# Graph message passing with top-32 features, then slice attention, 12500 nodes

A Trainium2 kernel in raw Bass, and a series of changes to it. Each change is traced through the code, then its result is given.

The kernel works in three phases of raw engine blocks, with every cross-engine order inside a block given by a semaphore count. The first phase plans which edge tiles each of the 98 node tiles needs, folds small weights together, and normalises, projects and sparsifies `x`, storing each message row as three bf16 parts. In the second phase `pool` gathers message rows into the 16 slots of `gathered`, `sp` turns landings into `messages_in`, and the tensor engine sums them per node tile with one-hot matmuls while `used` paces the ring. The vector and scalar engines normalise the sums and form softmax slice weights, and the tensor engine accumulates the tokens in PSUM. The third phase runs attention over the tokens and writes `out`, tile by tile.

## The inputs

The reference program's inputs, by name, type and shape:

~~~text
x: float32 [12500, 256]
src: int32 [200000]
dst: int32 [200000]
L0_gnn_W_self: float32 [256, 256]
L0_gnn_W_neigh: float32 [256, 256]
L0_ffn_W_fx: float32 [256, 512]
L0_ffn_b_fx: float32 [512]
L0_ffn_W_x: float32 [256, 512]
L0_ffn_b_x: float32 [512]
L0_ffn_W_slice: float32 [64, 64]
L0_ffn_b_slice: float32 [64]
L0_ffn_W_q: float32 [64, 64]
L0_ffn_W_k: float32 [64, 64]
L0_ffn_W_v: float32 [64, 64]
L0_ffn_W_out: float32 [512, 256]
L0_ffn_b_out: float32 [256]
L0_ffn_temperature: float32 [1, 8, 1, 1]
~~~

## The kernel

This version passes the check below. Parts that the changes do not touch are left out, as marked.

~~~python
from contextlib import ExitStack
import concourse.bass as bass
import numpy as np
from concourse import mybir
P = 128
N = 12500
D = 256
E = 200000
TOPK = 32
H = 8
DH = 64
G = 64
HG = H * G
TN = -(-N // P)
LAST = N - (TN - 1) * P
TE = -(-E // P)
CH = -(-TE // P)
FULL_E = E // P
LEFT_E = E - FULL_E * P
FULL_CH = FULL_E // P
LEFT_CH = FULL_E - FULL_CH * P
RING = 16
AHEAD = 32
EPS = 1e-5
TAKEN = -3.0e38
FAR = float(1 << 20)
MAXE = 4096.0
XCH = 14
# ... lines 29 to 40 left out
    def slot(self, m):
        return self.at % m
# ... lines 43 to 55 left out
def build(nc, x, src, dst, w_self, w_neigh, w_fx, b_fx, w_x, b_x, w_slice, b_slice, w_q, w_k, w_v, w_out, b_out,
          temperature, out):
    f32, bf16, i32 = mybir.dt.float32, mybir.dt.bfloat16, mybir.dt.int32
    ALU, ACT, AX = mybir.AluOpType, mybir.ActivationFunctionType, mybir.AxisListType
    messages = nc.dram_tensor("messages", [TN * P, 3 * D], bf16, kind="Internal").ap()
    weights_t = nc.dram_tensor("weights_t", [TN, P, HG], f32, kind="Internal").ap()
    plan_dram = nc.dram_tensor("plan_dram", [TN + 1, 4], i32, kind="Internal").ap()
    whole = ExitStack()
    def keeper(stack):
        return (lambda name, shape, dt: stack.enter_context(nc.sbuf_tensor(name, shape, dt)),
                lambda name: stack.enter_context(nc.psum_tensor(name, [P, 512], f32)),
                lambda name: stack.enter_context(nc.semaphore(name)))
# ... lines 68 to 80 left out
    norm_sum = sb("norm_sum", [P, HG], f32)
    def x_tile(t):
        return x_all[:, bass.ds(t.i, 1), :].rearrange("p o d -> p (o d)")
    with ExitStack() as one:
# ... lines 85 to 142 left out
        FIRST, LOOP, LOOP_END, END = -3, 3, TN - 3, TN
        TOPS = 8
        block = one.enter_context(nc.Block())
        @block.sync
        def _(sp):
            sp.wait_ge(pads_set, 3)
            for rows, ints in ((dst, dst_int), (src, src_int)):
                sp.dma_start(ints[:, 0:FULL_CH, :],
                             rows[0:FULL_CH * P * P].rearrange("(c p n) -> p c n", p=P, n=P)).then_inc(edges_in, 16)
                sp.dma_start(ints[0:LEFT_CH, FULL_CH, :],
                             rows[FULL_CH * P * P:FULL_E * P].rearrange("(p n) -> p n", n=P)).then_inc(edges_in, 16)
                sp.dma_start(ints[LEFT_CH:LEFT_CH + 1, FULL_CH, 0:LEFT_E],
                             rows[FULL_E * P:E].rearrange("(p n) -> p n", p=1)).then_inc(edges_in, 16)
            sp.dma_start(wx[:, :, :], w_x.rearrange("(c p) n -> p c n", p=P)).then_inc(weights_in, 16)
            sp.dma_start(ws_pair[0:G, 0:G], w_slice).then_inc(weights_in, 16)
            sp.dma_start(ws_pair[G:P, G:P], w_slice).then_inc(weights_in, 16)
            with nc.allow_non_contiguous_dma(reason="512 single values, once"):
                sp.dma_start(bx_cols[:, :], b_x.rearrange("(c p) -> p c", p=P)).then_inc(weights_in, 16)
            sp.dma_start(bs_row[:, :], b_slice.rearrange("(o n) -> o n", o=1).broadcast_to([P, G])).then_inc(weights_in, 16)
            sp.dma_start(temp[:, :], temperature.rearrange("a h b c -> a (h b c)").broadcast_to([P, H])).then_inc(weights_in, 16)
            sp.dma_start(w_both[:, :, 0:D], w_self.rearrange("(c p) n -> p c n", p=P)).then_inc(weights_in, 16)
            sp.dma_start(w_both[:, :, D:2 * D], w_neigh.rearrange("(c p) n -> p c n", p=P)).then_inc(weights_in, 16)
            for a in range(0, TN - 1, XCH):
                b = min(a + XCH, TN - 1)
                sp.dma_start(x_all[:, a:b, :], x[a * P:b * P, :].rearrange("(t p) d -> p t d", p=P)).then_inc(x_in, 16)
            sp.dma_start(x_all[0:LAST, TN - 1, :], x[(TN - 1) * P:N, :]).then_inc(x_in, 16)
            sp.wait_ge(prep, 25)
            sp.dma_start(plan_dram, plan_i[0:TN + 1, :]).then_inc(plan_out, 16)
            sp.wait_ge(plan_out, 16)
            sp.dma_start(plan[:, :], plan_dram.rearrange("t f -> (t f)").rearrange("(o n) -> o n", o=1)).then_inc(plan_in, 16)
            def store(t):
                sp.wait_ge(part3, t.i + 1)
                sp.dma_start(messages[bass.ds(t.i * P, P), :], parts[:, t.slot(2), :]).then_inc(stored[t.slot(2)], 16)
            sweep(sp, 0, 0, TN, TN - 1, 2, store)
            sp.wait_ge(plan_in, 16)
            for s in stored:
                sp.wait_ge(s, 16 * (TN // 2))
        @block.gpsimd
        def _(pool):
            nc.gpsimd.iota(win_int[:, :], pattern=[[P, TN + 1]], base=0, channel_multiplier=0).then_inc(tables_made, 1)
            nc.gpsimd.iota(edge_int[:, :], pattern=[[P, CH]], base=1, channel_multiplier=1).then_inc(tables_made, 1)
            nc.gpsimd.iota(node_int[:, :], pattern=[[1, P]], base=0, channel_multiplier=0).then_inc(tables_made, 1)
            pool.wait_ge(consts_made, 3)
            nc.gpsimd.affine_select(out=ident[:, :], in_=ident[:, :], compare_op=ALU.not_equal, fill=1.0, base=0,
                                    pattern=[[-1, P]], channel_multiplier=1).then_inc(tables_made, 1)
            nc.gpsimd.affine_select(out=earlier[:, :], in_=earlier[:, :], compare_op=ALU.is_ge, fill=1.0, base=0,
                                    pattern=[[-1, P]], channel_multiplier=1).then_inc(tables_made, 1)
            def split(it):
                t = it.back(1)
                if not t.exists():
                    return
                s = t.slot(2)
                pool.wait_ge(part1, t.i + 1)
                wait(pool, part3, t.i - 1)
                nc.gpsimd.tensor_tensor(rest[:, s, :], sparse[:, s, :], parts[:, s, 0:D], ALU.subtract).then_inc(rest1, 1)
                pool.wait_ge(part2, t.i + 1)
                nc.gpsimd.tensor_tensor(parts[:, s, 2 * D:3 * D], rest[:, s, :], parts[:, s, D:2 * D],
                                        ALU.subtract).then_inc(part3, 1)
            sweep(pool, FIRST, LOOP, LOOP_END, END, 2, split)
        @block.scalar
        def _(act):
            nc.scalar.preload_act_table(ACT.Sqrt)
            for n in range(8):
                full = n % 4 < 3
                cols_of = src_cols if n < 4 else dst_cols
                width = 4 * P if full else (CH - 12) * P
                act.wait_ge(prep_pe, n + 1)
                nc.scalar.copy(cols_of[:, (n % 4) * 4 * P:(n % 4) * 4 * P + width],
                               ps_t[n % 2][:, 0:width]).then_inc(prep_act, 1)
            act.wait_ge(prep_pe, 9)
            nc.scalar.copy(wx_t[:, 0:2, :], ps_w[0][:, :].rearrange("p (a k) -> p a k", a=2)).then_inc(prep_act, 1)
            act.wait_ge(prep_pe, 10)
            nc.scalar.copy(wx_t[:, 2:4, :], ps_w[1][:, :].rearrange("p (a k) -> p a k", a=2)).then_inc(prep_act, 1)
            act.wait_ge(consts_made, 4)
            def step(it):
                t = it.back(-3)
                if t.exists():
                    s = t.slot(2)
                    act.wait_ge(means_made, t.i + 1)
                    wait(act, rstd_made, t.i - 1)
                    nc.scalar.activation(std[:, s:s + 1], mv[:, s, 1:2], ACT.Sqrt, bias=eps[:, :]).then_inc(std_made, 1)
                t = it.back(-2)
                if t.exists():
                    s = t.slot(2)
                    act.wait_ge(shift_made, t.i + 1)
                    wait(act, xt_done, t.i - 1)
                    nc.scalar.activation(xn[:, s, :], x_tile(t), ACT.Identity, bias=shift[:, s:s + 1],
                                         scale=rstd[:, s:s + 1]).then_inc(xn_done, 1)
                    act.wait_ge(xt_done, t.i + 1)
                    wait(act, h_done, t.i - 1)
                    nc.scalar.copy(xn_t[:, s, :, :].rearrange("p a b -> p (a b)"), ps_t[s][:, 0:D]).then_inc(xt_kept, 1)
                t = it.back(1)
                if t.exists():
                    s = t.slot(2)
                    act.wait_ge(sparse_done, t.i + 1)
                    wait(act, stored[s], t.round(2) * 16)
                    nc.scalar.copy(parts[:, s, 0:D], sparse[:, s, :]).then_inc(part1, 1)
                t = it.back(-1)
                if t.exists():
                    s = t.slot(2)
                    act.wait_ge(h_done, t.i + 1)
                    wait(act, sparse_done, t.i - 1)
                    nc.scalar.copy(neigh[:, s, :], ps_h[s][:, D:2 * D]).then_inc(neigh_kept, 1)
                t = it.back(1)
                if t.exists():
                    s = t.slot(2)
                    act.wait_ge(rest1, t.i + 1)
                    nc.scalar.copy(parts[:, s, D:2 * D], rest[:, s, :]).then_inc(part2, 1)
            sweep(act, FIRST, LOOP, LOOP_END, END, 2, step)
        @block.vector
        def _(dve):
# ... lines 254 to 257 left out
            nc.vector.memset(ident[:, :], 0.0).then_inc(consts_made, 1)
            nc.vector.memset(earlier[:, :], 0.0).then_inc(consts_made, 1)
            nc.vector.memset(ones[:, :], 1.0).then_inc(consts_made, 1)
            nc.vector.memset(eps[:, :], EPS).then_inc(consts_made, 1)
            nc.vector.memset(plan_f[:, :], 1.0)
            dve.wait_ge(tables_made, 3)
            nc.vector.tensor_copy(window[:, :], win_int[:, :])
            nc.vector.tensor_scalar(minus_window[:, :], win_int[:, :], -1.0, None, ALU.mult)
            nc.vector.tensor_copy(edge_no[:, :], edge_int[:, :])
            nc.vector.tensor_copy(node_row[:, :], node_int[:, :])
# ... lines 268 to 274 left out
            dve.wait_ge(prep, 5)
            nc.vector.tensor_tensor(tail_f[:, :], tail_f[:, :], dst_f[:, FULL_CH, :], ALU.add).then_inc(prep, 1)
            dve.wait_ge(prep, 6)
            nc.vector.tensor_reduce(dmin[:, FULL_CH:CH], tail_f[:, :], AX.X, ALU.min).then_inc(prep, 1)
# ... lines 279 to 291 left out
            nc.vector.tensor_reduce(last_part[:, :], starts[:, :, :], AX.X, ALU.max).then_inc(prep, 1)
            nc.vector.tensor_scalar(edge_no[:, :], edge_no[:, :], -1.0, MAXE, ALU.mult, ALU.add).then_inc(prep, 1)
            dve.wait_ge(prep, 13)
            nc.vector.tensor_tensor(needed[:, :, :], needed[:, :, :], per_edge_tile(edge_no), ALU.mult).then_inc(prep, 1)
            dve.wait_ge(prep, 14)
            nc.vector.tensor_reduce(first_part[:, :], needed[:, :, :], AX.X, ALU.max).then_inc(prep, 1)
            dve.wait_ge(prep_pe, 11)
            nc.vector.tensor_reduce(cols[0:TN, 0:2], ps_p[0][0:TN, 0:2 * P].rearrange("t (a p) -> t a p", a=2), AX.X,
                                    ALU.max).then_inc(prep, 1)
            dve.wait_ge(prep, 16)
            nc.vector.tensor_scalar(cols[0:TN, 2:3], cols[0:TN, 0:1], 1.0, None, ALU.min).then_inc(prep, 1)
            nc.vector.tensor_scalar(cols[0:TN, 3:4], cols[0:TN, 1:2], -1.0, MAXE - 1.0, ALU.mult, ALU.add).then_inc(prep, 1)
            dve.wait_ge(prep, 18)
            nc.vector.tensor_tensor(plan_f[0:TN, 0:1], cols[0:TN, 2:3], cols[0:TN, 3:4], ALU.mult).then_inc(prep, 1)
            dve.wait_ge(prep, 19)
            nc.vector.tensor_tensor(cols[0:TN, 4:5], cols[0:TN, 0:1], plan_f[0:TN, 0:1], ALU.subtract).then_inc(prep, 1)
            dve.wait_ge(prep, 20)
            nc.vector.tensor_scalar(plan_f[0:TN, 1:2], cols[0:TN, 4:5], 1.0, None, ALU.max).then_inc(prep, 1)
            dve.wait_ge(prep_pe, 12)
            nc.vector.tensor_copy(plan_f[0:TN + 1, 2:3], ps_p[1][0:TN + 1, 0:1]).then_inc(prep, 1)
            nc.vector.tensor_scalar(plan_f[0:TN + 1, 3:4], ps_p[1][0:TN + 1, 0:1], float(AHEAD - 1), None,
                                    ALU.add).then_inc(prep, 1)
            dve.wait_ge(prep, 23)
            nc.vector.tensor_copy(plan_i[0:TN + 1, :], plan_f[0:TN + 1, :]).then_inc(prep, 1)
            dve.wait_ge(prep, 24)
            nc.vector.tensor_scalar(plan_i[0:TN + 1, 3:4], plan_i[0:TN + 1, 3:4], AHEAD.bit_length() - 1, None,
                                    ALU.arith_shift_right).then_inc(prep, 1)
            dve.wait_ge(weights_in, 128)
            nc.vector.tensor_scalar(temp[:, :], temp[:, :], 0.1, 5.0, ALU.max, ALU.min).then_inc(prep, 1)
            nc.vector.tensor_copy(bx_wide[:, :, :],
                                  bx_cols[:, :].rearrange("p (c o) -> p c o", o=1).broadcast_to([P, 4, P])).then_inc(prep, 1)
            dve.wait_ge(prep, 27)
            nc.vector.reciprocal(rtemp[:, :], temp[:, :]).then_inc(prep, 1)
            dve.wait_ge(prep, 28)
            by_head = rtemp[:, :].rearrange("p (h o) -> p h o", o=1).broadcast_to([P, H, G])
            for c in range(2):
                dve.wait_ge(prep_pe, 13 + c)
                nc.vector.tensor_tensor(w_logit[:, c, :].rearrange("p (h g) -> p h g", h=H),
                                        ps_w[c][:, :].rearrange("p (h g) -> p h g", h=H), by_head,
                                        ALU.mult).then_inc(prep, 1)
            dve.wait_ge(prep_pe, 15)
            b_heads = b_logit[:, :].rearrange("p (h g) -> p h g", h=H)
            nc.vector.tensor_tensor(b_heads, ps_p[0][:, :].rearrange("p (h g) -> p h g", h=H),
                                    bs_row[:, :].rearrange("p (o g) -> p o g", o=1).broadcast_to([P, H, G]),
                                    ALU.add).then_inc(prep, 1)
            dve.wait_ge(prep, 31)
            nc.vector.tensor_tensor(b_heads, b_heads, by_head, ALU.mult).then_inc(prep, 1)
            dve.wait_ge(x_in, 16 * (-(-(TN - 1) // XCH) + 1))
            def means(t):
                s = t.slot(2)
                nc.vector.bn_stats(stats[:, s, :], x_tile(t)).then_inc(stats_made, 1)
                dve.wait_ge(stats_made, t.i + 1)
                wait(dve, std_made, t.i - 1)
                dve.nop(nofuse=True)
                nc.vector.bn_aggr(mv[:, s, :], stats[:, s, :]).then_inc(means_made, 1)
            def shifts(t):
                s = t.slot(2)
                dve.wait_ge(std_made, t.i + 1)
                wait(dve, xn_done, t.i - 1)
                nc.vector.reciprocal(rstd[:, s:s + 1], std[:, s:s + 1]).then_inc(rstd_made, 1)
                dve.wait_ge(rstd_made, t.i + 1)
                nc.vector.tensor_scalar(shift[:, s:s + 1], mv[:, s, 0:1], rstd[:, s:s + 1], -1.0, ALU.mult,
                                        ALU.mult).then_inc(shift_made, 1)
            def top(t):
                s, done = t.slot(2), t.i * TOPS
                dve.wait_ge(neigh_kept, t.i + 1)
                nc.vector.tensor_tensor(x_tile(t), x_tile(t), ps_h[s][:, 0:D], ALU.add).then_inc(base_done, 1)
                for r in range(TOPK // 8):
                    seen = neigh[:, s, :] if r == 0 else left[:, :]
                    if r == 0:
                        wait(dve, sparse_done, t.i)
                    else:
                        dve.wait_ge(top_step, done + 2 * r)
                    dve.nop(nofuse=True)
                    nc.vector.max(top8[:, r, :], seen).then_inc(top_step, 1)
                    dve.wait_ge(top_step, done + 2 * r + 1)
                    dve.nop(nofuse=True)
                    nc.vector.match_replace(left[:, :], top8[:, r, :], seen, TAKEN).then_inc(top_step, 1)
                dve.wait_ge(top_step, done + TOPS)
                wait(dve, rest1, t.i - 1)
                nc.vector.scalar_tensor_tensor(sparse[:, s, :], left[:, :], TAKEN, neigh[:, s, :], ALU.is_equal,
                                               ALU.mult).then_inc(sparse_done, 1)
            def step(it):
                if it.back(-3).exists():
                    means(it.back(-3))
                if it.back(-2).exists():
                    shifts(it.back(-2))
                if it.exists():
                    top(it)
            sweep(dve, FIRST, LOOP, LOOP_END, END, 2, step)
        @block.tensor
        def _(pe):
# ... lines 384 to 386 left out
                rows = src_f if n < 4 else dst_f
                chunks = range((n % 4) * 4, min((n % 4) * 4 + 4, CH))
                wait(pe, prep_act, n - 1)
                for c in chunks:
                    done = nc.tensor.transpose(ps_t[n % 2][:, (c % 4) * P:(c % 4 + 1) * P], rows[:, c, :], ident[:, :])
                done.then_inc(prep_pe, 1)
            pe.wait_ge(weights_in, 128)
            for n in range(2):
                for c in range(2):
                    for k in range(2):
                        at = (2 * c + k) * P
                        done = nc.tensor.transpose(ps_w[n][:, at:at + P], wx[:, k, (2 * n + c) * P:(2 * n + c + 1) * P],
                                                   ident[:, :])
                done.then_inc(prep_pe, 1)
            pe.wait_ge(prep, 15)
            nc.tensor.transpose(ps_p[0][0:TN, 0:P], last_part[:, :], ident[:, :])
            nc.tensor.transpose(ps_p[0][0:TN, P:2 * P], first_part[:, :], ident[:, :]).then_inc(prep_pe, 1)
            pe.wait_ge(prep, 21)
            nc.tensor.matmul(ps_p[1][0:TN + 1, 0:1], earlier[0:TN, 0:TN + 1], plan_f[0:TN, 1:2], start=True,
                             stop=True).then_inc(prep_pe, 1)
            pe.wait_ge(prep_act, 10)
            for k in range(2):
                for n in range(4):
                    done = nc.tensor.matmul(ps_w[k][:, n * P:(n + 1) * P], wx_t[:, n, k * P:(k + 1) * P], ws_pair[:, :],
                                            start=True, stop=True)
                done.then_inc(prep_pe, 1)
            pe.wait_ge(prep, 27)
            for n in range(4):
                done = nc.tensor.matmul(ps_p[0][:, n * P:(n + 1) * P], bx_wide[:, n, :], ws_pair[:, :], start=True, stop=True)
            done.then_inc(prep_pe, 1)
            def step(it):
                t = it.back(-2)
                if t.exists():
                    s = t.slot(2)
                    pe.wait_ge(xn_done, t.i + 1)
                    wait(pe, xt_kept, t.i - 1)
                    if t.is_first():
                        pe.wait_ge(prep_act, 8)
                    nc.tensor.transpose(ps_t[s][:, 0:P], xn[:, s, 0:P], ident[:, :])
                    nc.tensor.transpose(ps_t[s][:, P:D], xn[:, s, P:D], ident[:, :]).then_inc(xt_done, 1)
                t = it.back(-1)
                if t.exists():
                    s = t.slot(2)
                    pe.wait_ge(xt_kept, t.i + 1)
                    wait(pe, neigh_kept, t.i - 1)
                    wait(pe, base_done, t.i - 1)
                    nc.tensor.matmul(ps_h[s][:, :], xn_t[:, s, 0, :], w_both[:, 0, :], start=True, stop=False)
                    nc.tensor.matmul(ps_h[s][:, :], xn_t[:, s, 1, :], w_both[:, 1, :], start=False, stop=True).then_inc(h_done, 1)
            sweep(pe, FIRST, LOOP, LOOP_END, END, 2, step)
    with ExitStack() as two:
        sb, pb, sem = keeper(two)
        index = sb("index", [P, AHEAD], i32)
        onehot = sb("onehot", [P, AHEAD, P], bf16)
        gathered = sb("gathered", [P, RING, 3 * D + 2], bf16)
        zeros = sb("zeros", [P, D + 1], bf16)
        rdeg = sb("rdeg", [P, 2, 2], f32)
# ... lines 443 to 452 left out
        weights = sb("weights", [P, 2, HG], f32)
        total = sb("total", [P, 2, H], f32)
        turned = sb("turned", [P, 2, HG], f32)
        ps_sum = [pb("ps_sum0"), pb("ps_sum1")]
        ps_x, ps_l, ps_s = pb("ps_x"), pb("ps_l"), pb("ps_s")
        ps_tok = [pb("ps_tok0"), pb("ps_tok1")]
        ps_norm = pb("ps_norm")
        consts_made = sem("consts_made2")
        landed = [sem(f"landed{j}") for j in range(RING)]
        index_ready, onehot_ready, messages_in, used = sem("index_ready"), sem("onehot_ready"), sem("messages_in"), sem("used")
        summed, add_step, mean_added, xn_ready, xt_done, xt_kept, l_done, l_kept, l_step, l_ready = (
            sem("summed"), sem("add_step"), sem("mean_added"), sem("xn_ready"), sem("xt_done2"), sem("xt_kept2"),
            sem("l_done"), sem("l_kept"), sem("l_step"), sem("l_ready"))
        rough_made = sem("rough_made")
        exp_done, w_step, w_ready, tokens_done, turned_kept, sums_kept = (
            sem("exp_done"), sem("w_step"), sem("w_ready"), sem("tokens_done"), sem("turned_kept"), sem("sums_kept"))
        stored = [sem("w_stored0"), sem("w_stored1")]
        ADDS, WAYS = 8, 2
        LOOP, LOOP_END, END = 6, TN - 4, TN + 5
        STEPS_MAX = TE * TN
        def planned(eng, t, field, most):
            at = bass.ds(t.i * 4 + field, 1) if isinstance(t, Tile) else slice(t * 4 + field, t * 4 + field + 1)
            return eng.value_load(plan[0:1, at], min_val=0, max_val=most)
        def edge_column(first, i):
            return bass.ds(nc.s_assert_within(first + i, 0, TE - 1,
                                              skip_runtime_bounds_check_because="the plan names edge tiles that exist"), 1)
        block = two.enter_context(nc.Block())
        @block.sync
        def _(sp):
            rounds = planned(sp, TN, 3, STEPS_MAX)
            with sp.Fori(0, rounds) as k:
                for j in range(AHEAD):
                    sp.wait_ge(landed[j % RING], k * (16 * AHEAD // RING) + 16 * (j // RING + 1))
                    sp.sem_inc(messages_in, 1)
        @block.gpsimd
        def _(pool):
            rounds = planned(pool, TN, 3, STEPS_MAX)
            with pool.Fori(0, rounds) as k:
                for j in range(AHEAD):
                    pool.wait_ge(index_ready, k * AHEAD + (j + 1))
                    pool.wait_ge(used, k * AHEAD + (j + 1 + AHEAD - RING))
                    pool.wait_ge(landed[j % RING], k * (16 * AHEAD // RING) + 16 * (j // RING))
                    pool.nop(nofuse=True)
                    nc.gpsimd.indirect_dma_start(
                        gathered[:, j % RING, 0:3 * D], None, messages,
                        bass.IndirectOffsetOnAxis(ap=index[:, j:j + 1], axis=0)).then_inc(landed[j % RING], 16)
        @block.scalar
        def _(act):
            nc.scalar.preload_act_table_set("natural_log_exp_and_others")
            def indices(t):
                first, steps, before = (planned(act, t, f, m) for f, m in ((0, TE - 1), (1, TE), (2, STEPS_MAX)))
                with act.Fori(0, steps) as i:
                    s = act.snap(before + i)
                    act.wait_ge(used, s + 1)
                    nc.scalar.copy(index[:, bass.ds(s % AHEAD, 1)], src_cols[:, edge_column(first, i)]).then_inc(index_ready, 1)
            def step(it):
                if it.exists():
                    indices(it)
                t = it.back(1)
                if t.exists():
                    act.wait_ge(add_step, t.i * ADDS + 5)
                    nc.scalar.activation(rough[:, 0:1], spread[:, :], ACT.Ln).then_inc(rough_made, 1)
                    act.wait_ge(rough_made, t.i * 2 + 1)
                    nc.scalar.activation(rough[:, 1:2], rough[:, 0:1], ACT.Exp, scale=-0.5).then_inc(rough_made, 1)
                t = it.back(2)
                if t.exists():
                    s = t.slot(2)
                    act.wait_ge(xt_done, t.i + 1)
                    wait(act, l_done, t.i - 1)
                    nc.scalar.copy(xn_t[:, s, :, :].rearrange("p a b -> p (a b)"), ps_x[:, 0:D]).then_inc(xt_kept, 1)
                t = it.back(4)
                if t.exists():
                    s = t.slot(2)
                    act.wait_ge(l_ready, t.i + 1)
                    wait(act, tokens_done, t.i - 1)
                    nc.scalar.activation(weights[:, s, :], logits[:, s, :], ACT.Exp).then_inc(exp_done, 1)
                t = it.back(5)
                if t.exists():
                    s = t.slot(2)
                    act.wait_ge(tokens_done, t.i + 1)
                    wait(act, stored[s], t.round(2) * 16)
                    nc.scalar.copy(turned[:, s, :], ps_s[:, :]).then_inc(turned_kept, 1)
                    act.wait_ge(turned_kept, t.i + 1)
                    act.dma_start(weights_t[bass.ds(t.i, 1), :, :].rearrange("o p n -> p (o n)"),
                                  turned[:, s, :]).then_inc(stored[s], 16)
            sweep(act, 0, LOOP, LOOP_END, END, 4, step)
            steps = planned(act, TN, 2, STEPS_MAX)
            act.wait_ge(index_ready, steps)
            act.nop(nofuse=True).then_inc(index_ready, AHEAD)
            for s in stored:
                act.wait_ge(s, 16 * (TN // 2))
        @block.vector
        def _(dve):
            nc.vector.memset(zeros[:, :], 0.0).then_inc(consts_made, 1)
            nc.vector.memset(gathered[:, :, 3 * D:3 * D + 1], 1.0).then_inc(consts_made, 1)
            def onehots(t):
                first, steps, before = (planned(dve, t, f, m) for f, m in ((0, TE - 1), (1, TE), (2, STEPS_MAX)))
                with dve.Fori(0, steps) as i:
                    s = dve.snap(before + i)
                    dve.wait_ge(used, s + 1)
                    nc.vector.tensor_scalar(
                        onehot[:, bass.ds(s % AHEAD, 1), :].rearrange("p o n -> p (o n)"), node_row[:, :],
                        dst_cols[:, edge_column(first, i)], minus_window[:, bass.ds(t.i, 1)], ALU.subtract,
                        ALU.is_equal).then_inc(onehot_ready, 1)
            def add_mean(t):
                s, done = t.slot(2), t.i * ADDS
                dve.wait_ge(summed, t.i + 1)
                nc.vector.tensor_scalar(rdeg[:, s, 0:1], ps_sum[s][:, D:D + 1], 1.0, None, ALU.max).then_inc(add_step, 1)
                dve.wait_ge(add_step, done + 1)
                nc.vector.reciprocal(rdeg[:, s, 1:2], rdeg[:, s, 0:1]).then_inc(add_step, 1)
                dve.wait_ge(add_step, done + 2)
                nc.vector.scalar_tensor_tensor(x_tile(t), ps_sum[s][:, 0:D], rdeg[:, s, 1:2], x_tile(t), ALU.mult,
                                               ALU.add).then_inc(mean_added, 1)
                dve.wait_ge(mean_added, t.i + 1)
                dve.nop(nofuse=True)
                nc.vector.bn_stats(stats[:, :], x_tile(t)).then_inc(add_step, 1)
                dve.wait_ge(add_step, done + 3)
                dve.nop(nofuse=True)
                nc.vector.bn_aggr(mv[:, :], stats[:, :]).then_inc(add_step, 1)
                dve.wait_ge(add_step, done + 4)
                nc.vector.tensor_scalar(spread[:, :], mv[:, 1:2], EPS, None, ALU.add).then_inc(add_step, 1)
            def norm(t):
                done = t.i * ADDS
# ... lines 576 to 578 left out
                dve.wait_ge(add_step, done + 6)
                nc.vector.tensor_scalar(error[:, :], error[:, :], -0.5, 1.5, ALU.mult, ALU.add).then_inc(add_step, 1)
                dve.wait_ge(add_step, done + 7)
                nc.vector.tensor_tensor(rstd[:, :], rough[:, 1:2], error[:, :], ALU.mult).then_inc(add_step, 1)
# ... lines 583 to 590 left out
            def less_peak(t):
                s = t.slot(2)
                dve.wait_ge(l_done, t.i + 1)
                wait(dve, exp_done, t.i - 1)
                nc.vector.tensor_tensor(logits[:, s, :], ps_l[:, :], b_logit[:, :], ALU.add).then_inc(l_kept, 1)
                dve.wait_ge(l_kept, t.i + 1)
                nc.vector.tensor_reduce(peak[:, :], by_head(logits[:, s, :]), AX.X, ALU.max).then_inc(l_step, 1)
# ... lines 598 to 600 left out
            def normalise(t):
                s, done = t.slot(2), t.i * WAYS
                dve.wait_ge(exp_done, t.i + 1)
                nc.vector.tensor_reduce(total[:, 0, :], by_head(weights[:, s, :]), AX.X, ALU.add).then_inc(w_step, 1)
                dve.wait_ge(w_step, done + 1)
                nc.vector.reciprocal(total[:, 1, :], total[:, 0, :]).then_inc(w_step, 1)
# ... lines 607 to 609 left out
            def step(it):
                for back, stage in ((0, onehots), (1, add_mean), (3, less_peak), (4, normalise), (1, norm)):
                    if it.back(back).exists():
                        stage(it.back(back))
            sweep(dve, 0, LOOP, LOOP_END, END, 4, step)
            dve.wait_ge(tokens_done, TN)
            for c in range(2):
# ... lines 617 to 619 left out
        def _(pe):
            pe.wait_ge(consts_made, 2)
            pe.nop(nofuse=True).then_inc(used, AHEAD)
            def sum_messages(t):
                steps, before = planned(pe, t, 1, TE), planned(pe, t, 2, STEPS_MAX)
                acc = ps_sum[t.slot(2)]
                wait(pe, mean_added, t.i - 1)
                nc.tensor.matmul(acc[:, 0:D + 1], zeros[:, 0:P], zeros[:, :], start=True, stop=False, skip_group_check=True)
                with pe.Fori(0, steps) as i:
                    s = pe.snap(before + i)
                    pe.wait_ge(onehot_ready, s + 1)
                    pe.wait_ge(messages_in, s + 1)
                    hot = onehot[:, bass.ds(pe.snap(s % AHEAD), 1), :].rearrange("p o n -> p (o n)")
                    slot = bass.ds(pe.snap(s % RING), 1)
                    for part in range(3):
                        width = D + (part == 2)
                        done = nc.tensor.matmul(
                            acc[:, 0:width], hot,
                            gathered[:, slot, part * D:part * D + width].rearrange("p o n -> p (o n)"),
                            start=False, stop=False, skip_group_check=True)
                    done.then_inc(used, 1)
                nc.tensor.matmul(acc[:, 0:D + 1], zeros[:, 0:P], zeros[:, :], start=False, stop=True,
                                 skip_group_check=True).then_inc(summed, 1)
            def turn_x(t):
                pe.wait_ge(xn_ready, t.i + 1)
# ... lines 645 to 648 left out
            def slice_logits(t):
                s = t.slot(2)
                pe.wait_ge(xt_kept, t.i + 1)
                wait(pe, l_kept, t.i)
                nc.tensor.matmul(ps_l[:, :], xn_t[:, s, 0, :], w_logit[:, 0, :], start=True, stop=False)
                nc.tensor.matmul(ps_l[:, :], xn_t[:, s, 1, :], w_logit[:, 1, :], start=False, stop=True).then_inc(l_done, 1)
            def tokens(t):
                s, x4 = t.slot(2), t.slot(4)
                rows = LAST if t.is_last() else P
                pe.wait_ge(w_ready, t.i + 1)
                wait(pe, turned_kept, t.i)
                for c in range(2):
                    nc.tensor.matmul(ps_tok[c][:, :], xn[0:rows, x4, c * P:(c + 1) * P], weights[0:rows, s, :],
                                     start=t.is_first(), stop=t.is_last(), skip_group_check=True)
                nc.tensor.matmul(ps_norm[:, :], ones[0:rows, :], weights[0:rows, s, :], start=t.is_first(),
                                 stop=t.is_last(), skip_group_check=True)
                for c in range(4):
                    done = nc.tensor.transpose(ps_s[:, c * P:(c + 1) * P], weights[:, s, c * P:(c + 1) * P], ident[:, :])
                done.then_inc(tokens_done, 1)
            def step(it):
                for back, stage in ((0, sum_messages), (1, turn_x), (2, slice_logits), (4, tokens)):
                    if it.back(back).exists():
                        stage(it.back(back))
            sweep(pe, 0, LOOP, LOOP_END, END, 4, step)
            steps = planned(pe, TN, 2, STEPS_MAX)
            pe.wait_ge(used, steps + AHEAD)
            pe.nop(nofuse=True).then_inc(used, AHEAD)
    with ExitStack() as three:
        sb, pb, sem = keeper(three)
        wfx = sb("wfx", [P, 2, HG], f32)
        bfx = sb("bfx", [1, HG], f32)
        wqkv = sb("wqkv", [DH, 3, DH], f32)
        wo = sb("wo", [DH, H, D], f32)
        bo = sb("bo", [P, D], f32)
        rnorm = sb("rnorm", [DH, HG], f32)
        token = sb("token", [DH, HG], f32)
        q_t, k_t, v = sb("q_t", [DH, HG], f32), sb("k_t", [DH, HG], f32), sb("v", [G, HG], f32)
        att, att_t, o_t = sb("att", [G, HG], f32), sb("att_t", [G, HG], f32), sb("o_t", [DH, HG], f32)
        peak3, total3 = sb("peak3", [G, H], f32), sb("total3", [G, 2, H], f32)
        w_final = sb("w_final", [P, 4, D], f32)
        turned = sb("turned3", [P, 4, HG], f32)
        result = sb("result", [P, 4, D], f32)
        ps = [pb(f"ps3_{n}") for n in range(8)]
        weights_in, dve_step, pe_step, act_step = sem("weights_in3"), sem("dve_step"), sem("pe_step"), sem("act_step")
        biased, product, added = sem("biased"), sem("product"), sem("added")
        turned_in = [sem(f"turned_in{j}") for j in range(4)]
        out_done = [sem(f"out_done{j}") for j in range(4)]
        LOOPS = TN // 4 * 4
        block = three.enter_context(nc.Block())
        @block.sync
        def _(sp):
            sp.dma_start(wfx[:, :, :], w_fx.rearrange("(c p) n -> p c n", p=P)).then_inc(weights_in, 16)
            sp.dma_start(bfx[:, :], b_fx.rearrange("(o n) -> o n", o=1)).then_inc(weights_in, 16)
            for j, w in enumerate((w_q, w_k, w_v)):
                sp.dma_start(wqkv[:, j, :], w).then_inc(weights_in, 16)
            sp.dma_start(wo[:, :, :], w_out.rearrange("(h d) n -> d h n", d=DH)).then_inc(weights_in, 16)
            sp.dma_start(bo[:, :], b_out.rearrange("(o n) -> o n", o=1).broadcast_to([P, D])).then_inc(weights_in, 16)
            def load(t):
                s = t.slot(4)
                wait(sp, product, t.i - 3)
                sp.dma_start(turned[:, s, :],
                             weights_t[bass.ds(t.i, 1), :, :].rearrange("o p n -> p (o n)")).then_inc(turned_in[s], 16)
            sweep(sp, 0, 4, LOOPS, TN - 1, 4, load)
        @block.gpsimd
        def _(pool):
            pool.wait_ge(weights_in, 112)
            def bias(t):
                nc.gpsimd.tensor_tensor(x_tile(t), x_tile(t), bo[:, :], ALU.add).then_inc(biased, 1)
            sweep(pool, 0, 0, LOOPS, TN - 1, 4, bias)
        @block.scalar
        def _(act):
            nc.scalar.preload_act_table(ACT.Exp)
            act.wait_ge(pe_step, 2)
            nc.scalar.copy(k_t[:, :], ps[2][0:DH, :]).then_inc(act_step, 1)
            act.wait_ge(dve_step, 7)
            nc.scalar.activation(att[:, :], att[:, :], ACT.Exp, scale=float(DH) ** -0.5).then_inc(act_step, 1)
            def store(t):
                s = t.slot(4)
                act.wait_ge(added, t.i + 1)
                if t.is_last():
                    act.dma_start(out[(TN - 1) * P:N, :], result[0:LAST, s, :]).then_inc(out_done[s], 16)
                else:
                    act.dma_start(out[bass.ds(t.i * P, P), :], result[:, s, :]).then_inc(out_done[s], 16)
            sweep(act, 0, 0, LOOPS, TN - 1, 4, store)
            for s in range(4):
                act.wait_ge(out_done[s], 16 * ((TN - s + 3) // 4))
        @block.vector
        def _(dve):
            def by_head(a):
                return a[:, :].rearrange("p (h g) -> p h g", h=H)
            def wide(a):
                return a.rearrange("p (h o) -> p h o", o=1).broadcast_to([a.shape[0], H, G])
            nc.vector.tensor_scalar(rnorm[:, :], norm_sum[0:DH, :], 1e-5, None, ALU.add).then_inc(dve_step, 1)
            dve.wait_ge(dve_step, 1)
            nc.vector.reciprocal(rnorm[:, :], rnorm[:, :]).then_inc(dve_step, 1)
            dve.wait_ge(dve_step, 2)
            dve.wait_ge(pe_step, 1)
            nc.vector.tensor_tensor(token[:, :], ps[0][0:DH, :], rnorm[:, :], ALU.mult).then_inc(dve_step, 1)
            dve.wait_ge(pe_step, 2)
            nc.vector.tensor_copy(q_t[:, :], ps[1][0:DH, :]).then_inc(dve_step, 1)
            dve.wait_ge(pe_step, 3)
            nc.vector.tensor_copy(v[:, :], ps[3][0:G, :]).then_inc(dve_step, 1)
            dve.wait_ge(pe_step, 4)
            nc.vector.tensor_reduce(peak3[:, :], ps[4][0:G, :].rearrange("p (h g) -> p h g", h=H), AX.X, ALU.max).then_inc(dve_step, 1)
            dve.wait_ge(dve_step, 6)
            nc.vector.tensor_tensor(by_head(att), ps[4][0:G, :].rearrange("p (h g) -> p h g", h=H), wide(peak3[:, :]),
                                    ALU.subtract).then_inc(dve_step, 1)
            dve.wait_ge(act_step, 2)
            nc.vector.tensor_reduce(total3[:, 0, :], by_head(att), AX.X, ALU.add).then_inc(dve_step, 1)
            dve.wait_ge(dve_step, 8)
            nc.vector.reciprocal(total3[:, 1, :], total3[:, 0, :]).then_inc(dve_step, 1)
            dve.wait_ge(dve_step, 9)
            nc.vector.tensor_tensor(by_head(att), by_head(att), wide(total3[:, 1, :]), ALU.mult).then_inc(dve_step, 1)
            dve.wait_ge(pe_step, 5)
            nc.vector.tensor_copy(att_t[:, :], ps[5][0:G, :]).then_inc(dve_step, 1)
            dve.wait_ge(pe_step, 6)
            nc.vector.tensor_copy(o_t[:, :], ps[0][0:DH, :]).then_inc(dve_step, 1)
            dve.wait_ge(pe_step, 7)
            for n in range(2):
                nc.vector.tensor_copy(w_final[:, 2 * n:2 * n + 2, :],
                                      ps[6 + n][:, :].rearrange("p (c d) -> p c d", c=2)).then_inc(dve_step, 1)
            def add(t):
                s = t.slot(4)
                dve.wait_ge(biased, t.i + 1)
                wait(dve, out_done[s], t.round(4) * 16)
                dve.wait_ge(product, t.i + 1)
                nc.vector.tensor_tensor(result[:, s, :], ps[s][:, 0:D], x_tile(t), ALU.add).then_inc(added, 1)
            sweep(dve, 0, 4, LOOPS, TN - 1, 4, add)
        @block.tensor
        def _(pe):
# ... lines 779 to 787 left out
            nc.tensor.matmul(ps[1][0:DH, :], wqkv[:, 0, :], token[:, :], start=True, stop=True)
            nc.tensor.matmul(ps[2][0:DH, :], wqkv[:, 1, :], token[:, :], start=True, stop=True).then_inc(pe_step, 1)
            for h in range(H):
                done = nc.tensor.matmul(ps[3][0:G, head(h)], token[:, head(h)], wqkv[:, 2, :], start=True, stop=True)
# ... lines 792 to 822 left out
INPUTS = ['x', 'src', 'dst', 'L0_gnn_W_self', 'L0_gnn_W_neigh', 'L0_ffn_W_fx', 'L0_ffn_b_fx', 'L0_ffn_W_x',
          'L0_ffn_b_x', 'L0_ffn_W_slice', 'L0_ffn_b_slice', 'L0_ffn_W_q', 'L0_ffn_W_k', 'L0_ffn_W_v',
          'L0_ffn_W_out', 'L0_ffn_b_out', 'L0_ffn_temperature']
def kernel(**inputs):
# ... lines 827 to 830 left out
    for name in INPUTS:
        a = np.ascontiguousarray(inputs[name])
        arrays[f"in_{name}"] = a
        args.append(nc.dram_tensor(f"in_{name}", a.shape, mybir.dt.from_np(a.dtype), kind="ExternalInput").ap())
    out = nc.dram_tensor("out", (N, D), mybir.dt.float32, kind="ExternalOutput").ap()
# ... lines 836 to 838 left out
~~~

## The check

Each version is built for the chip and then run in the instruction-level simulator with its race detector on. The run must end, and the outputs must be finite and agree with the reference within bounds. A version can fail by a data race (a PSUM bank conflict among them), a semaphore race, a deadlock, NaN or inf, wrong values, a read of memory that it has not written, or a refusal by the build. The simulator fills memory that was never written with NaN and refuses most reads of bytes that still belong to an earlier tile.

## Change 1, to the kernel above

This one passes the check and is taken as given; a later change starts from it.

~~~diff
--- before.py
+++ after.py
@@ -402,7 +402,8 @@
             nc.tensor.transpose(ps_p[0][0:TN, 0:P], last_part[:, :], ident[:, :])
             nc.tensor.transpose(ps_p[0][0:TN, P:2 * P], first_part[:, :], ident[:, :]).then_inc(prep_pe, 1)
             pe.wait_ge(prep, 21)
-            nc.tensor.matmul(ps_p[1][0:TN + 1, 0:1], earlier[0:TN, 0:TN + 1], plan_f[0:TN, 1:2], start=True,
+            nc.tensor.matmul(ps_p[1][0:TN + 1, 0:1], earlier[0:TN, 0:TN + 1], plan_f[0:TN, 1:2], start=True, stop=True)
+            nc.tensor.matmul(ps_p[1][0:TN + 1, 1:2], earlier[0:TN, 0:TN + 1], plan_f[0:TN, 1:2], start=True,
                              stop=True).then_inc(prep_pe, 1)
             pe.wait_ge(prep_act, 10)
             for k in range(2):
~~~

## Change 2, to the kernel above

This one passes the check and is taken as given; a later change starts from it.

~~~diff
--- before.py
+++ after.py
@@ -491,7 +491,6 @@
                 for j in range(AHEAD):
                     pool.wait_ge(index_ready, k * AHEAD + (j + 1))
                     pool.wait_ge(used, k * AHEAD + (j + 1 + AHEAD - RING))
-                    pool.wait_ge(landed[j % RING], k * (16 * AHEAD // RING) + 16 * (j // RING))
                     pool.nop(nofuse=True)
                     nc.gpsimd.indirect_dma_start(
                         gathered[:, j % RING, 0:3 * D], None, messages,
~~~

## Change 3, on top of change 2

~~~diff
--- before.py
+++ after.py
@@ -468,7 +468,7 @@
             sem("exp_done"), sem("w_step"), sem("w_ready"), sem("tokens_done"), sem("turned_kept"), sem("sums_kept"))
         stored = [sem("w_stored0"), sem("w_stored1")]
         ADDS, WAYS = 8, 2
-        LOOP, LOOP_END, END = 6, TN - 4, TN + 5
+        LOOP, LOOP_END, END = 7, TN - 3, TN + 4
         STEPS_MAX = TE * TN
         def planned(eng, t, field, most):
             at = bass.ds(t.i * 4 + field, 1) if isinstance(t, Tile) else slice(t * 4 + field, t * 4 + field + 1)
@@ -486,7 +486,7 @@
                     sp.sem_inc(messages_in, 1)
         @block.gpsimd
         def _(pool):
-            rounds = planned(pool, TN, 3, STEPS_MAX)
+            rounds = planned(pool, TN, 3, STEPS_MAX) + 1
             with pool.Fori(0, rounds) as k:
                 for j in range(AHEAD):
                     pool.wait_ge(index_ready, k * AHEAD + (j + 1))
~~~

The change shifts the second phase's `LOOP`, `LOOP_END` and `END` by one and makes `pool` run one round of gathers more than the plan names. Two things are to be checked: whether `sweep` with `END` at `TN + 4` still reaches `it.back(5)` of the last tile, and whether `index_ready` and `used` reach every count that `pool`'s rounds wait for.

In the first phase `END` is `TN`, and the stage `it.back(1)` of tile `TN - 1` falls on `TN` itself, so `sweep` includes `END`. Here `TN + 4` less 5 is `TN - 1`, so the last tile's final stage is reached. From 7 to 95 lie 88 iterations, 22 trips of four.

Call S the planned total and R = (S + 31) >> 5. `act` brings `index_ready` to S + 32; `pe` brings `used` to S + 32 and finally S + 64. `pool` now runs 32(R + 1) gathers, at least S + 32. Gather S + 16 needs `index_ready` S + 17 and `used` S + 33, both given. It writes the `gathered` slot of gather S, a padding gather. `pe` awaits `messages_in` only up to S, which covers gather S - 1, and the version it starts from has no `landed` wait in `pool`. The Trainium skill, "DMA: Bandwidth & Descriptors", states that one queue does not order two DMAs' writes, so these two race. No matmul reads either, so this overlap alone spoils no output on a chip.

Unless 32 divides S, `index_ready` also stops short of the last gathers and `pool` parks. That starts at gather S + 32, after the race.

Verdict: it fails with a data race.

Result: the version failed with a data race.

~~~text
RaceCondition: Single-core race (core 0)
WRITE(gathered) without proper synchronization with prior op WRITE(gathered) that updates landed10 to 1664, but this WRITE only waited on landed10 >= 1648. Both are SDMA packets (numbered per (queue, engine) ring, over the whole run, in the order their producers registered them): prior is packets on SWDGE queue 0 (qPoolDynamic) engines 0,1,2,3,4,5,6,7,8,9,10,11,12,13,14,15 (#1658 on engine 0); current is packets on SWDGE queue 0 (qPoolDynamic) engines 0,1,2,3,4,5,6,7,8,9,10,11,12,13,14,15 (#1674 on engine 0): same ring (engine 0), but no packet from #1658 up to (not including) #1674 carries DM [cut]
[cut]
~~~

## Change 4, on top of change 1

~~~diff
--- before.py
+++ after.py
@@ -411,7 +411,7 @@
                     done = nc.tensor.matmul(ps_w[k][:, n * P:(n + 1) * P], wx_t[:, n, k * P:(k + 1) * P], ws_pair[:, :],
                                             start=True, stop=True)
                 done.then_inc(prep_pe, 1)
-            pe.wait_ge(prep, 27)
+            pe.wait_ge(prep, 25)
             for n in range(4):
                 done = nc.tensor.matmul(ps_p[0][:, n * P:(n + 1) * P], bx_wide[:, n, :], ws_pair[:, :], start=True, stop=True)
             done.then_inc(prep_pe, 1)
~~~

The change lowers the tensor engine's wait on `prep` from 27 to 25 before the four matmuls that read `bx_wide` and write `ps_p[0]`. Two things are to be checked: whether the vector engine's earlier reads of `ps_p[0]` are complete before the matmuls overwrite it, and whether the write of `bx_wide` is complete before they read it.

The vector engine reads `ps_p[0]` in the `tensor_reduce` into `cols[0:TN, 0:2]`, whose increment makes `prep` 16; `dve.wait_ge(prep, 16)` follows it. The increment to 25 belongs to the shift of `plan_i`, issued behind `dve.wait_ge(prep, 24)`. A count of 25 therefore includes that read, and the matmuls overwrite `ps_p[0]` only after it. The next vector read of that bank waits for `prep_pe` 15, which these matmuls produce.

After the shift the vector engine waits for `weights_in`, clamps `temp` for `prep` 26, and copies `bx_cols` into `bx_wide` for `prep` 27. The matmuls take `bx_wide[:, n, :]` as an operand. With the wait at 25, the tensor engine may pass while the clamp or the copy has still to run.

Its other printed waits do not help: `prep` 21 is older, `weights_in` comes from DMAs, and `prep_act` 10 comes from the scalar engine. No count places the copy into `bx_wide` before its read. The first of the four matmuls races with that write, and the bias built from `ps_p[0]` can rest on values that were never `b_x`.

Verdict: it fails with a data race.

Result: the version failed with a data race.

~~~text
RaceCondition: Single-core race (core 0)
READ(bx_wide) without proper synchronization with prior op WRITE(bx_wide) which is DVE instruction #40, but this READ is only synchronized with DVE instructions through #38.
Prior Instruction I-426 : DVE TensorCopy out=[dt.float32@bx_wide_set:[[512, 128], [1, 512]]] in=[dt.float32@bx_cols_set:[[4, 128], [1, 4], [0, 128]]]  update:S[prep]++1
Current Instruction I-888 :  PE Matmult wait:S[prep]>=25 out=[dt.float32@ps_p0_set:[[512, 128], [1, 128]]] in=[dt.float32@ws_pair_set:[[128, 128], [1, 128]], dt.float32@bx_wide_set:[[512, 128], [1, 128]]] start_tensor_calc=True stop_tensor_calc=True tile_size=(128, 128) tile_position=(0, 0) 
~~~

## Change 5, to the kernel above

~~~diff
--- before.py
+++ after.py
@@ -334,7 +334,7 @@
             nc.vector.tensor_tensor(b_heads, ps_p[0][:, :].rearrange("p (h g) -> p h g", h=H),
                                     bs_row[:, :].rearrange("p (o g) -> p o g", o=1).broadcast_to([P, H, G]),
                                     ALU.add).then_inc(prep, 1)
-            dve.wait_ge(prep, 31)
+            dve.wait_ge(prep, 29)
             nc.vector.tensor_tensor(b_heads, b_heads, by_head, ALU.mult).then_inc(prep, 1)
             dve.wait_ge(x_in, 16 * (-(-(TN - 1) // XCH) + 1))
             def means(t):
@@ -354,8 +354,9 @@
                                         ALU.mult).then_inc(shift_made, 1)
             def top(t):
                 s, done = t.slot(2), t.i * TOPS
+                dve.wait_ge(h_done, t.i + 1)
+                nc.vector.tensor_tensor(x_tile(t), x_tile(t), ps_h[s][:, 0:D], ALU.add).then_inc(base_done, 1)
                 dve.wait_ge(neigh_kept, t.i + 1)
-                nc.vector.tensor_tensor(x_tile(t), x_tile(t), ps_h[s][:, 0:D], ALU.add).then_inc(base_done, 1)
                 for r in range(TOPK // 8):
                     seen = neigh[:, s, :] if r == 0 else left[:, :]
                     if r == 0:
~~~

The change lowers the `prep` wait before the in-place multiply of `b_heads` from 31 to 29, and moves the addition into `x_tile(t)` ahead of the `neigh_kept` wait, behind `h_done`. Two things are to be checked: whether the sum in `b_heads` is complete before the multiply reads it, and whether vector and scalar accesses to the `ps_h[s]` bank are safe without that order.

`prep` becomes 28 with the reciprocal into `rtemp`, 29 and 30 with the two products into `w_logit`, and 31 with the addition that writes `b_heads`, a view of `b_logit`. The multiply reads `b_heads` and writes it in place. Its wait for 29 is met by the first `w_logit` product, two vector instructions before the addition completes.

Both instructions are on the vector engine, but the Trainium skill, "VectorE: DVE Perf Modes", states that its pipeline flush does not make a same-engine read after write safe, and names a semaphore or an intervening vector op among the remedies. No other wait and no other vector op stands between them, so the multiply can read parts of `b_logit` before the sum has landed: a data race there.

`ps_h[s]` is one bank of 512 f32 columns. `act` copies columns `D:2 * D` behind `h_done`, and now the vector engine reads columns `0:D` behind `h_done` too. Different columns do not help: two engines reading one bank and quadrant at once collide on the chip. This second fault lies in `top`, run by the sweep after the multiply, so the race on `b_logit` is met first.

Verdict: it fails with a data race.

Result: the version failed with a data race.

~~~text
RaceCondition: Single-core race (core 0)
READ(b_logit) without proper synchronization with prior op WRITE(b_logit) which is DVE instruction #44, but this READ is only synchronized with DVE instructions through #42.
Prior Instruction I-435 : DVE TensorTensor wait:S[prep_pe]>=15 out=[dt.float32@b_logit_set:[[512, 128], [1, 512]]] in=[dt.float32@ps_p0_set:[[512, 128], [1, 512]], dt.float32@bs_row_set:[[64, 128], [0, 8], [1, 64]]] op=AluOpType.add  update:S[prep]++1
Current Instruction I-437 : DVE TensorTensor wait:S[prep]>=29 out=[dt.float32@b_logit_set:[[512, 128], [1, 512]]] in=[dt.float32@b_logit_set:[[512, 128], [1, 512]], dt.float32@rtemp_set:[[8, 128], [1, 8], [0, 64]]] op=AluOpType.mult  update:S[prep]++1
~~~
